# A change to a kernel

A Trainium2 kernel in raw Bass. Each change is traced through the code before it is run; then its result is given, and at the end why.

## The inputs

From the reference program:

~~~python
kernel_name = 'mk_seq_postln_d1_jaxref_r8_41ce86'
_drawn_inputs = setup_inputs
def setup_inputs(seed: int=0):
    np.random.seed(seed)
    _w = jnp.asarray
    def _L0_attn_setup():
        import jax, jax.numpy as jnp
        import numpy as np
        HEADS = 16
        DIM_HEAD = 64
        B, T, C = (4, 256, 128)
        def apply_rope(x):
            d = x.shape[-1]
            seq_len = x.shape[1]
            inv_freq = 1.0 / 10000.0 ** (jnp.arange(0, d, 2, dtype=jnp.float32) / d)
            pos = jnp.arange(seq_len, dtype=jnp.float32)
            ang = pos[:, None] * inv_freq[None, :]
            sin = jnp.sin(ang)[None]
            cos = jnp.cos(ang)[None]
            x1, x2 = (x[..., 0::2], x[..., 1::2])
            rot = jnp.stack([x1 * cos - x2 * sin, x1 * sin + x2 * cos], axis=-1)
            return rot.reshape(x.shape)
        key = jax.random.key(seed)
        ks = jax.random.split(key, 6)
        inner = HEADS * DIM_HEAD
        w = 0.02
        return {'x': jax.random.normal(ks[0], (B, T, C), dtype=jnp.float32), 'Wq': jax.random.normal(ks[1], (C, inner), dtype=jnp.float32) * w, 'Wk': jax.random.normal(ks[2], (C, inner), dtype=jnp.float32) * w, 'Wv': jax.random.normal(ks[3], (C, inner), dtype=jnp.float32) * w, 'Wo': jax.random.normal(ks[4], (inner, C), dtype=jnp.float32) * w, 'bo': jnp.zeros((C,), dtype=jnp.float32)}
    _L0_attn_in = _L0_attn_setup()
    def _L0_ffn_setup():
        import jax, jax.numpy as jnp
        import numpy as np
        B, S, H, E, K, I = (4, 256, 128, 8, 2, 512)
        GATE_EPS = 1e-06
        LN_EPS = 1e-05
        key = jax.random.key(seed)
        k0, k1, k2, k3 = jax.random.split(key, 4)
        x = jax.random.normal(k0, (B, S, H), jnp.float32)
        gate_w = jax.random.normal(k1, (E, H), jnp.float32) * np.float32(np.sqrt(2.0 / (H + E)))
        expert_bias = jnp.zeros((E,), jnp.float32)
        w_up = jax.random.normal(k2, (E, I, H), jnp.float32) * np.float32(np.sqrt(2.0 / (H + I)))
        w_down = jax.random.normal(k3, (E, H, I), jnp.float32) * np.float32(np.sqrt(2.0 / (H + I)))
        return {'x': x, 'gate_w': gate_w, 'expert_bias': expert_bias, 'w_up': w_up, 'w_down': w_down}
    _L0_ffn_in = _L0_ffn_setup()
    _d = {'L0_attn_x': _L0_attn_in['x'], 'L0_attn_Wq': _L0_attn_in['Wq'], 'L0_attn_Wk': _L0_attn_in['Wk'], 'L0_attn_Wv': _L0_attn_in['Wv'], 'L0_attn_Wo': _L0_attn_in['Wo'], 'L0_attn_bo': _L0_attn_in['bo'], 'L0_ffn_gate_w': _L0_ffn_in['gate_w'], 'L0_ffn_expert_bias': _L0_ffn_in['expert_bias'], 'L0_ffn_w_up': _L0_ffn_in['w_up'], 'L0_ffn_w_down': _L0_ffn_in['w_down']}
    _x0 = _d['L0_attn_x']
    _d['L0_attn_x'] = jax.random.normal(jax.random.fold_in(jax.random.key(seed), 1), (8, 512, 128), dtype=_x0.dtype)
    del _x0
    return _d
def setup_inputs(seed=0):
    import zlib
    import numpy as np
    out = dict(_drawn_inputs(seed))
    spreads = {'L0_attn_bo': (0.0, 0.1), 'L0_ffn_expert_bias': (0.0, 0.1)}
    factors = {'L0_attn_Wq': 8.0, 'L0_attn_Wk': 8.0}
    for name, (base, spread) in spreads.items():
        noise = np.random.default_rng([zlib.crc32(name.encode()), seed]).standard_normal(out[name].shape)
        drawn = base * np.exp(spread * noise) if base else spread * noise
        out[name] = jnp.asarray(drawn.astype(out[name].dtype))
    for name, factor in factors.items():
        out[name] = (out[name] * factor).astype(out[name].dtype)
    return out
~~~

## The kernel

This version passes the check below. Parts that the changes do not touch are left out, as marked.

~~~python
import concourse.bass as bass
from concourse import mybir
from contextlib import ExitStack
from itertools import accumulate
F32 = mybir.dt.float32
F32R = mybir.dt.float32r
ALU = mybir.AluOpType
ACT = mybir.ActivationFunctionType
AX = mybir.AxisListType
P = 128
B, T, C = 8, 512, 128
D = 64
HEADS = 16
PAIRS = HEADS // 2
E, I = 8, 512
QB = T // P
NT = B * QB
IB = I // P
UNITS = B * PAIRS
BLK = 2 * QB
ORDER = [(0, 3), (1, 3), (0, 2), (1, 2), (0, 0), (1, 0), (0, 1), (1, 1)]
GROUPS = [[3], [2, 0], [1]]
FIRST_OF = [0, 2, 6]
DONE_BY = [2, 6, 8]
# ... lines 25 to 29 left out
VS = 4
VBLOCKS = B * PAIRS // VS * QB
K = 2
def tiles_begun(batches):
    return (batches * T * K + E * (P - 1)) // P
TILES = tiles_begun(B)
TABLE = TILES + -TILES % 4
REGION = B * T + P
# ... lines 38 to 43 left out
EARLY = (FRONT * T * K - E * (P - 1)) // P
EARLY -= EARLY % GROUP
PARTS = ((0, QB // 2), (QB // 2, QB))
# ... lines 47 to 52 left out
LAST_ROW = Y0 + (B * T - LAST_ROWS) * K
# ... lines 54 to 59 left out
STATS_AT, NORM_AT, TURN_AT, LOGITS_AT, PICK_AT, CHOOSE_AT, RANK_AT, PLACE_AT = 1, 2, 3, 4, 5, 6, 7, 0
# ... lines 61 to 82 left out
POOL_NORMS, LAST_NORMS = (0, 0, 0, 1, 1, 1, 0, 0), QB - PARTS[1][0]
# ... lines 84 to 95 left out
def build_block(nc, xT_h, x_h, wqk_h, wv_h, wo_h, bo_h, cos_h, sin_h, gate_h, ebias_h, wup_h, wdown_h, xrows, yrows, turns, out_h):
    ctx = ExitStack()
    with ctx:
# ... lines 99 to 109 left out
        causal = sb("causal", [P, T])
        cos_t = sb("cos_t", [P, T])
        sin_t = sb("sin_t", [P, T])
# ... lines 113 to 127 left out
        x_next = sb("x_next", [P, T])
        x_hi, x_lo = ([sb(f"{n}{i}", [P, T], F32R) for i in range(2)] for n in ("x_hi", "x_lo"))
# ... lines 130 to 132 left out
        qk = [sb(f"qk{i}", [P, 2, T]) for i in range(2)]
        qT, kT = ([qk[i][:, which, :] for i in range(2)] for which in range(2))
# ... lines 135 to 138 left out
        turning = shared[:, 2 * QB * VS * P + PAIRS * P:2 * QB * VS * P + PAIRS * P + 4 * T].rearrange("p (i t) -> p i t", t=T)
        q_cos, q_rot, k_rot, k_even = (turning[:, i, :] for i in range(4))
        qk_rot = turning[:, 1:3, :]
        PT = [sb(f"PT{i}", [P, T // SQ, 2 * QB, SQ]) for i in range(2)]
        OT = [sb(f"OT{i}", [P, T]) for i in range(2)]
        Sm_of = {3: sb("Sm3", [P, 2, T]), 2: sb("Sm2", [P, 2, 3 * P]), 0: sb("Sm0", [P, 2, P]), 1: sb("Sm1", [P, 2, 2 * P])}
        Sm = [Sm_of[qb][:, h, :] for h, qb in ORDER]
        (Pr_all, turned_pr, k_odd), f_acc = in_turn(
            [("Pr_all", [P, QB * (QB + 1) * P], F32), ("turned_pr", [P, LANES, 2 * QB, SQ], F32), ("k_odd", [P, T], F32)],
            ("f_acc", [P, NT, C], F32))
        k_cos = [k_even, k_odd[:, :]]
        ends = list(accumulate((qb + 1) * P for h, qb in ORDER))
        Pr = [Pr_all[:, end - (qb + 1) * P:end] for end, (h, qb) in zip(ends, ORDER)]
        nmax = sb("nmax", [P, BLK])
        rsum = [sb(f"rsum{i}", [P, BLK]) for i in range(2)]
        rinv = sb("rinv", [P, BLK])
# ... lines 155 to 158 left out
        x1T = sb("x1T", [P, T])
# ... lines 160 to 176 left out
        sums = [sb(f"sums{i}", [P, LATE_SEGMENTS + LATE_SEGMENTS + 1]) for i in range(2)]
# ... lines 178 to 189 left out
        v_old, v_old_more = shared[:, 0:T], shared[:, T:2 * T]
        xt += [t[:, i * ROW:i * ROW + ROW] for t in (cos_t, sin_t, qT[1], v_old) for i in range(3)]
        xT = [sb(f"xT{i}", [P, P]) for i in range(4)]
        w_tile = [sb(f"w_tile{i}", [P, I]) for i in range(2)] + [qT[0], kT[0]]
# ... lines 194 to 200 left out
        ROOTS = [[(0, 0, HEAD)], [(0, HEAD, FRONT), (1, 0, HEAD)], [(0, FRONT, KNOWN), (1, HEAD, FRONT)],
# ... lines 202 to 204 left out
        token_id = causal[:, 0:LAST_ROWS]
        meets = [Sm_of[2][:, :, :].rearrange("p h n -> p (h n)")[:, i * LAST_ROWS:(i + 1) * LAST_ROWS] for i in range(DIRECT)]
        def root_at(norm, batch):
            at = 0
            for part in ROOTS:
                for n, first, end in part:
                    if n == norm and first <= batch < end:
                        return at + QB * (batch - first)
                    at += QB * (end - first)
        def roots_of(norm, first, end):
            return slice(root_at(norm, first), root_at(norm, first) + QB * (end - first))
        def part_roots(norm, part):
            at = root_at(norm, B - 1)
            return slice(at + PARTS[part][0], at + PARTS[part][1])
        def root_of(norm, i):
            at = root_at(norm, i // QB) + i % QB
            return rstd2[:, at:at + 1]
        S_all = ps("S_all", (P, 4, 512))
        SB = [S_all[:, i, :] for i in range(4)]
        TB = ps("TB", (P, 2, 512))
        AO = ps("AO", (P, 2, 512))
        AB, OB = AO[:, 0, :], AO[:, 1, :]
        def v_bank(block):
            return [SB[3][:, :], TB[:, 1, :], AB[:, :], OB[:, :]][block]
        def q_bank(u):
            return AB if u == 0 else OB if u == 1 else TB[:, 1, :]
        def k_bank(u):
            return SB[2] if u == 0 else TB[:, 0, :] if u == 1 else AB
        def o_bank(u):
# ... lines 234 to 241 stand in the diff
        def pt_block_rows(p, qb):
            return PT[p][:, LANES * qb:LANES * qb + LANES, 0:2 * qb + 2, :].rearrange("k a c s -> k c a s")
        def pt_rows(p, h, kb):
            return PT[p][:, LANES * kb:, 2 * kb + h, :]
        XB, HB, FB = [AB[:, 0:P], TB[:, 1, 0:P]], SB[0:3], [OB[:, 0:C], TB[:, 0, 0:C]]
        consts_in, rope_in, w0_in = sem("consts_in"), sem("rope_in"), sem("w0_in")
        zeros_set = sem("zeros_set")
        x_in = sem("x_in")
        x0_in, wv_in, x_next_in = sem("x0_in"), sem("wv_in"), sem("x_next_in")
        wv_high, wv_split = sem("wv_high"), sem("wv_split")
        wqk_in = [sem(f"wqk_in{i}") for i in range(PAIRS // 2)]
        w_high, w_split = sem("w_high"), sem("w_split")
        x_high, x_split = sem("x_high"), sem("x_split")
        wo_in = [sem("wo_in0"), sem("wo_in1")]
        pool_set = sem("pool_set")
        q_proj, k_proj, v_proj = sem("q_proj"), sem("k_proj"), sem("v_proj")
        q_read, k_read = sem("q_read"), sem("k_read")
        k_kept, swapped = sem("k_kept"), sem("swapped")
        q_ready, k_ready, v_ready = sem("q_ready"), sem("k_ready"), sem("v_ready")
        scored = sem("scored")
        maxed = sem("maxed")
# ... lines 263 to 267 left out
        pt_ready = sem("pt_ready")
# ... lines 269 to 287 left out
        tables_ready = sem("tables_ready")
# ... lines 289 to 318 left out
        def wait(eng, semaphore, count):
            if not isinstance(count, int) or count > 0:
                eng.wait_ge(semaphore, count)
# ... lines 322 to 326 left out
        def tiles(eng, emit, late=None):
# ... lines 328 to 331 left out
        def values(engine, table, at, n, limit):
            return nc.values_load_multi_w_load_instructions(table[0:1, bass.ds(at, n)], engines=[engine], min_val=0, max_val=limit)[1]
        def sent(b):
            return rows_sent[2] if b >= KNOWN else rows_sent[b % 2]
        def route_bank(b):
            return SB[3]
# ... lines 338 to 350 left out
        def _(sp):
            def attention_loads(u, p, n, batch, first, last):
                if first:
                    sp.dma_start(x_first[:, :], xT_h[:, 0:T]).then_inc(x0_in, 16)
# ... lines 355 to 362 left out
                if n == 0 and not last_batch(batch):
                    wait(sp, x_high, batch)
                    wait(sp, x_split, batch)
                    if batch == 1:
                        sp.wait_ge(v_proj, 3 * QB)
                    sp.dma_start(x_next[:, :], xT_h[:, bass.ds(batch * T + T, T)]).then_inc(x_next_in, 16)
                wait(sp, y_done, u - 1)
# ... lines 370 to 372 left out
                if n == 2 and not last_batch(batch):
                    load_x(batch + 1)
                if 1 <= u < 1 + E:
                    e = u - 1
                    sp.dma_start(wdown[:, e * IB:e * IB + IB, :], wdown_h[:, e * IB:e * IB + IB, :]).then_inc(w_in, 16)
                    sp.wait_ge(pad_set, 2)
                    sp.dma_start(xrows[SPARE + e * P:SPARE + e * P + P, :], pad_row(E + e)).then_inc(spare_sent, 16)
                if n == TURN_AT and batch > 0:
                    copy_rows(batch - 1)
                if u == CLEAR_AT:
                    for i in range(LAST_ROWS * K // P):
                        sp.dma_start(yrows[LAST_ROW + i * P:LAST_ROW + i * P + P, :], pad_rows[:, 0:C]).then_inc(cleared, 16)
                if u in EARLY_PLACES_AT:
                    sp.wait_ge(tables_ready, 1)
                    load_places(*EARLY_PLACES_AT[u])
                if u in EARLY_NUMBERS_AT:
                    of = EARLY_NUMBERS_AT[u]
# ... lines 390 to 401 stand in the diff
                        sp.wait_ge(pv_done, UNITS - VS)
                    if 4 in UP_AT[u]:
                        sp.wait_ge(wv_split, 2)
                    if 6 in UP_AT[u]:
                        sp.wait_ge(q_ready, UNITS)
                    load_up(UP_AT[u][0])
                    sp.wait_ge(maxed, BLK * u + BLK)
                    for e in UP_AT[u][1:]:
                        load_up(e)
            rows, experts = [], []
            def store_turned(u, p):
                sp.wait_ge(turned, 2 * u + 2)
                wait(sp, turns_in, LOADED * (u - 1))
                sp.dma_start(turns[p * P:p * P + P, :], turned_pr[:, :, :, :].rearrange("p b c s -> p (b c s)")).then_inc(stored, 16)
            def load_turned(u, p):
                sp.wait_ge(stored, 16 * (u + 1))
                wait(sp, pv_done, u - 1)
                squares = turns[p * P:p * P + P, :].rearrange("(a r) (b n) -> b r a n", r=SQ, b=LANES)
                for b in range(LANES):
                    sp.dma_start(PT[p][SQ * b:SQ * b + SQ, LANES * (QB - 1):, :, :].rearrange("k a c s -> k a (c s)"),
                                 squares[b]).then_inc(turns_in, 16)
            def swap(u, p):
                sp.wait_ge(k_read, u + 1)
                sp.wait_ge(q_read, u + 1)
                wait(sp, scored, BLK * (u - 1))
# ... lines 427 to 443 left out
            sp.wait_ge(tables_ready, 1)
            def load_y(b):
                for t in range(COMPLETE[b] - XT, COMPLETE[b]):
                    sp.wait_ge(ys_sent[t % XT], 16 * (t // XT + 1))
                y_v = yrows[Y0:Y0 + B * T * K, :].rearrange("(t p k) c -> p t (k c)", p=P, k=K)
                sp.dma_start(y_buf(b), y_v[:, QB * b:QB * b + QB, :]).then_inc(y_in[b], 16)
            def load_last(part):
# ... lines 451 to 453 left out
                y_v = yrows[Y0:Y0 + B * T * K, :].rearrange("(t p k) c -> p t (k c)", p=P, k=K)
# ... lines 455 to 465 left out
            def load_rows(t, s):
                if t == 8:
                    sp.wait_ge(scored, BLK * UNITS)
                    sp.wait_ge(k_ready, UNITS)
                    sp.wait_ge(q_read, UNITS)
                if t == XT - 3:
                    sp.wait_ge(pv_done, UNITS)
                wait(sp, x_tr, t - XT + 1)
                wait(sp, ys_sent[s], 16 * (t // XT))
                sp.dma_start(xt[s], xrows[bass.ds(rows[t], P), :]).then_inc(xt_in[s], 16)
            def load_weights(t):
                if t == 2:
                    sp.wait_ge(scored, BLK * (UNITS - 1))
                wait(sp, up_done, t - AHEAD + 1)
                sp.dma_start(w_tile[t % AHEAD][:, :], wup_h[:, bass.ds(experts[t] * I, I)]).then_inc(w_tile_in[t % AHEAD], 16)
            for t in range(TILES):
                if t == EARLY:
                    sp.wait_ge(tables_ready, 2)
# ... lines 484 to 498 left out
            def send_out(b):
                sp.wait_ge(normed2, b + 1)
                wait(sp, last_normed, sum(POOL_NORMS[:b + 1]))
# ... lines 502 to 511 left out
            half = NT - LAST_NORMS
            sp.wait_ge(normed2, B)
            sp.dma_start(out_v[:, NT - QB:half, :], f_acc[:, NT - QB:half, :]).then_inc(out_sent, 16)
            sp.wait_ge(end_normed, 1)
            sp.dma_start(out_v[:, half:NT, :], f_acc[:, half:NT, :]).then_inc(out_sent, 16)
            sp.wait_ge(out_sent, 16 * (B + 1))
        @block.gpsimd
        def _(pool):
            nc.gpsimd.memset(ident[:, :], 0.0).then_inc(pool_set, 1)
            nc.gpsimd.memset(causal[:, :], 0.0).then_inc(pool_set, 1)
# ... lines 522 to 538 left out
            nc.gpsimd.affine_select(out=causal[:, T - P:T], in_=causal[:, T - P:T], compare_op=ALU.is_ge, fill=NEG,
                                    base=0, pattern=[[-1, P]], channel_multiplier=1).then_inc(pool_set, 1)
            def rotate_q(u, p):
                pool.wait_ge(swapped, SWAPPED * (2 * u + 1 if u < PLAIN else u + PLAIN + 1))
                nc.gpsimd.tensor_tensor(qT[p][:, :], q_cos, qT[p][:, :], ALU.add).then_inc(q_ready, 1)
            def turn_k(u):
                pool.wait_ge(k_kept, u - PLAIN + 1)
                nc.gpsimd.tensor_tensor(k_rot, k_cos[u % 2], sin_t[:, :], ALU.mult)
                nc.gpsimd.tensor_tensor(k_cos[u % 2], k_cos[u % 2], cos_t[:, :], ALU.mult).then_inc(k_read, 1)
# ... lines 548 to 557 left out
            def split_values(i):
                half = slice(i * VS * P, (i + 1) * VS * P)
                pool.wait_ge(wv_in, 16)
                nc.gpsimd.tensor_copy(wv_parts[:, 0, half], wv[:, half]).then_inc(wv_high, 1)
                pool.wait_ge(wv_high, i + 1)
                nc.gpsimd.tensor_tensor(wv_parts[:, 1, half], wv[:, half], wv_parts[:, 0, half], ALU.subtract).then_inc(wv_split, 1)
            def norm_tile(b, i):
                if i == 0:
                    pool.wait_ge(refined, NEWTON * STEPS * (b + 1))
                    wait(pool, rows_sent[b % 2], 16 * QB * K * (b // 2))
# ... lines 568 to 571 left out
            def norm_half(b, half):
                for i in range(QB // 2 * half, QB // 2 * half + QB // 2):
                    norm_tile(b, i)
                if half == 1:
# ... lines 576 to 580 left out
            def refine_x1(b):
                pool.wait_ge(routed, ROUTE * b + SEED)
                for i in range(NEWTON):
                    step = NEWTON * STEPS * b + STEPS * i
                    wait(pool, refined, step)
# ... lines 586 to 619 left out
            def whole(t, half):
                done(nc.gpsimd.tensor_tensor(counted_t[:, :], next_row, region[:, :], ALU.subtract))
                done(nc.gpsimd.tensor_scalar(t[:, :], counted_t[:, :], 1.0 / P, half * (P / 2 - 0.5) / P, ALU.mult, ALU.add))
# ... lines 623 to 721 left out
            for choice, (step, count) in enumerate((
                    (maxed, BLK * u), (maxed, BLK * UNITS), (exped, BLK * UNITS), (pt_ready, 2 * UNITS), (pv_done, UNITS),
# ... lines 724 to 744 left out
            def space():
                wait(pool, spaced, spaces[0])
# ... lines 747 to 757 left out
        def _(pe):
            def project(bank, n, which, batch):
                at = (n % 2) * 2 * P + which * P
                if isinstance(batch, int) and batch == 0:
                    return nc.tensor.matmul(bank[:, :], w_stage[n // 2][:, at:at + P], x_first[:, :], start=True, stop=True)
                high, low = (wqk[:, n // 2, i, at:at + P] for i in range(2))
                nc.tensor.matmul(bank[:, :], high, x_hi[batch % 2][:, :], start=True, stop=False)
                nc.tensor.matmul(bank[:, :], low, x_hi[batch % 2][:, :], start=False, stop=False)
                return nc.tensor.matmul(bank[:, :], high, x_lo[batch % 2][:, :], start=False, stop=True)
            def inputs_ready(n, batch):
                if isinstance(batch, int) and batch == 0:
                    pe.wait_ge(w0_in if n == 0 else wqk_in[n // 2], 16)
                    pe.wait_ge(x0_in, 16)
                elif n == 0:
                    pe.wait_ge(w_split, PAIRS // 2)
                    pe.wait_ge(x_split, batch)
            def project_q(u, n, batch):
                inputs_ready(n, batch)
# ... lines 776 to 782 stand in the diff
                if u == 2:
                    pe.wait_ge(v_ready, 3)
                elif u == 3:
                    pe.wait_ge(k_kept, 1)
                elif u > 3:
                    pe.wait_ge(y_read, 2 * (u - 4) + 1)
                project(k_bank(u), n, 1, batch).then_inc(k_proj, 1)
            def project_v(block, bank=None):
                group, i = block // QB, block % QB
                tokens = slice(i * P, i * P + P)
                pairs = slice(group % 2 * VS * P, (group % 2 + 1) * VS * P)
                if bank is None:
                    bank = OB
                    u = block - QB + 1
                    if u == 1:
                        pe.wait_ge(v_ready, QB)
                    else:
                        pe.wait_ge(y_read, 2 * (u - 1))
                if group < 3:
                    x = x_first
                    if block == 0:
                        pe.wait_ge(wv_in, 16)
                    if group == 2:
                        x = x_next
                        pe.wait_ge(x_next_in, 16)
                    last = nc.tensor.matmul(bank, x[:, tokens], wv[:, pairs], start=True, stop=True)
                else:
                    if i == 0:
                        pe.wait_ge(x_split, group // 2)
                        pe.wait_ge(wv_split, 2)
                    high, low = x_hi[group // 2 % 2][:, tokens], x_lo[group // 2 % 2][:, tokens]
                    nc.tensor.matmul(bank, high, wv_parts[:, 0, pairs], start=True, stop=False)
                    nc.tensor.matmul(bank, high, wv_parts[:, 1, pairs], start=False, stop=False)
                    last = nc.tensor.matmul(bank, low, wv_parts[:, 0, pairs], start=False, stop=True)
                last.then_inc(v_proj, 1)
            def score(u, p, group):
                for i, qb in enumerate(GROUPS[group]):
# ... lines 820 to 826 stand in the diff
                if u == UNITS - 1 and group > 0:
# ... lines 828 to 840 stand in the diff
                        rows = Pr[ORDER.index((h, qb))][:, kb * P:kb * P + P]
                        last = nc.tensor.transpose(to[:, at:at + P], rows, ident[:, :])
                        at += P
                last.then_inc(transposed, 1)
            def attend(u, p):
                pe.wait_ge(v_ready, QB * (u // VS + 1))
                pe.wait_ge(turns_in, LOADED * (u + 1))
                if u < UNITS - 1:
                    pe.wait_ge(k_kept, min(u + 2, UNITS - PLAIN))
                    if u + 3 >= UNITS:
                        pe.wait_ge(y_read, 2 * (u - 1) + 1)
                for kb in reversed(range(QB)):
                    if kb == 2:
                        pe.wait_ge(pt_ready, 2 * u + 1)
                    if kb == 1:
                        pe.wait_ge(pt_ready, 2 * u + 2)
                    for h in range(2):
                        to = o_bank(u)[D * h:D * h + D, kb * P:T].rearrange("d (t s) -> d t s", s=SQ)
# ... lines 859 to 862 left out
            def project_out(u, p):
                pe.wait_ge(wo_in[p], 16 * (u // 2 + 1))
                pe.wait_ge(o_ready, u + 1)
                if u == UNITS - 1:
                    pe.wait_ge(pt_ready, 2 * UNITS)
                    pe.wait_ge(maxed, BLK * UNITS)
# ... lines 869 to 873 left out
                for i in range(QB):
                    for h in range(2):
                        half = slice(D * h, D * h + D)
                        last = nc.tensor.matmul(y_bank(u)[h][:, i * P:i * P + P], OT[p][half, i * P:i * P + P],
                                                wo[p][half, :], start=True, stop=True)
                last.then_inc(y_done, 1)
            def bank_free(b, u):
                if b == B - 1:
                    pe.wait_ge(y_read, 2 * UNITS)
                else:
                    pe.wait_ge(maxed, BLK * u + DONE_BY[1])
# ... lines 885 to 904 left out
            def warm_up():
                pe.wait_ge(zeros_set, 1)
                zeros = PT[0][:, 0, 0:LANES, :].rearrange("k c s -> k (c s)")
                for i in range(WARM):
                    nc.tensor.matmul(SB[0][:, 0:P], zeros, zeros, start=True, stop=True)
            def attention(u, p, n, batch, first, last):
                if first:
                    warm_up()
                    project_q(0, 0, 0)
                    project_k(0, 0, 0)
                    project_q(1, 1, 0)
                    project_k(1, 1, 0)
                    for block in range(QB - 1):
                        if block == 2:
                            pe.wait_ge(q_read, 1)
                        project_v(block, v_bank(block))
                    pe.wait_ge(pool_set, POOL_SET)
# ... lines 922 to 928 stand in the diff
                elif first:
                    pe.wait_ge(q_read, 2)
                    project_v(QB - 1, v_bank(QB - 1))
                    pe.wait_ge(k_read, 1)
                    pe.wait_ge(v_ready, 1)
                if batch > 0 and n == TURN_AT + 1:
                    pe.wait_ge(x1T_ready, batch)
                if batch > 0 and n == LOGITS_AT + 1:
                    pe.wait_ge(routed, ROUTE * (batch - 1) + LOGITS_READ)
                if batch > 1 and n == 0:
# ... lines 939 to 957 stand in the diff
                    logits(batch - 1, u)
                if batch > 0 and n == RANK_AT:
                    rank(batch - 1, u)
                if u == TABLE_AT:
                    turn_places(0, batch - 1, u)
                if not first:
                    attend(u - 1, 1 - p)
            def turn_places(n, b, u):
                pe.wait_ge(places_ready, n + 1)
                bank_free(b, u)
                nc.tensor.transpose(route_bank(b)[0:2, 0:P], places[:, :], ident[:, :]).then_inc(places_turned, 1)
            def transpose_x(t):
                pe.wait_ge(xt_in[t % XT], 16 * (t // XT + 1))
                nc.tensor.transpose(XB[t % 2], xt[t % XT][:, 0:C], ident[:, :]).then_inc(x_tr, 1)
            def up(t):
                if t < W_LOADS:
# ... lines 974 to 981 left out
            def down(t, e):
# ... lines 983 to 985 left out
                else:
                    wait(pe, y_ready, t - 1)
# ... lines 988 to 1032 left out
            def last_tables():
                pe.wait_ge(tables_ready, 2)
            tiles(pe, ffn, last_tables)
            down(TILES - 1, expert(TILES - 1))
            def add_direct(t):
# ... lines 1038 to 1042 left out
                for i in range(*PARTS[1]):
                    at = (i - PARTS[1][0]) * P
                    nc.tensor.matmul(SB[i][:, 0:C], meets[t - FIRST_DIRECT][:, at:at + P], ys[t % XT], start=(t == FIRST_DIRECT), stop=False)
            def add_choices(i, part):
# ... lines 1047 to 1049 left out
                nc.tensor.matmul(SB[i][:, 0:C], ident[:, :], y[:, i, 0:C], start=first, stop=False)
                nc.tensor.matmul(SB[i][:, 0:C], ident[:, :], y[:, i, C:K * C], start=False, stop=True).then_inc(last_summed, 1)
# ... lines 1052 to 1057 left out
        def _(act):
            nc.scalar.dma_start(w_stage[0][:, 0:2 * P], wqk_h[:, 0:2 * P]).then_inc(w0_in, 16)
            def copy_v(block, bank=None):
                group, i = block // QB, block % QB
                act.wait_ge(v_proj, block + 1)
                if i == 0:
                    wait(act, pv_done, VS * (group - 1))
                nc.scalar.activation(V[group % 2][:, i, :], OB if bank is None else bank, ACT.Copy).then_inc(v_ready, 1)
            def exp(u, p, j):
                g, (h, qb) = BLK * u + j, ORDER[j]
                group = [qb in members for members in GROUPS].index(True)
                act.wait_ge(maxed, g + 1)
                if group == 0:
                    wait(act, turned, 2 * (u - 1) + j + 1)
                elif j == FIRST_OF[group]:
                    wait(act, transposed, 2 * (u - 1) + group)
                if j == 0:
                    wait(act, inverted, u - 1)
                n = (qb + 1) * P
                nc.scalar.activation(Pr[j][:, 0:n], Sm[j], ACT.Exp, bias=nmax[:, j:j + 1], scale=-1.0,
                                     accum_out=rsum[p][:, h * QB + qb:h * QB + qb + 1]).then_inc(exped, 1)
            def copy_pt(u, p, group):
                act.wait_ge(transposed, 2 * u + group + (1 if u == UNITS - 1 else 0))
                if group == 1:
                    wait(act, pv_done, u - 1)
                source, at = turn_banks(u, group), 0
                for qb, blocks in turn_blocks(group):
                    n = len(blocks) * P
                    last = nc.scalar.activation(pt_block_rows(p, qb), source[:, at:at + n].rearrange("k (c a s) -> k c a s", a=LANES, s=SQ), ACT.Copy)
                    at += n
                last.then_inc(pt_ready, 1)
# ... lines 1089 to 1095 left out
            def copy_o(u, p):
                act.wait_ge(pv_done, u + 1)
                wait(act, y_done, u - 1)
# ... lines 1099 to 1102 left out
            def attention(u, p, n, batch, first, last):
                if first:
                    for block in range(QB):
                        copy_v(block, v_bank(block))
                if u >= 2:
                    copy_o(u - 2, p)
                if not first:
                    for j in range(FIRST_OF[2], BLK):
                        exp(u - 1, 1 - p, j)
                if n == HIGH_AT and not last_batch(batch):
                    act.wait_ge(x_next_in, 16 * (batch + 1))
                    wait(act, q_proj, PAIRS * batch)
                    nc.scalar.activation(x_hi[(batch + 1) % 2][:, :], x_next[:, :], ACT.Copy).then_inc(x_high, 1)
                if batch > 0 and n == PICK_AT:
                    exp_logits(batch - 1)
                exp(u, p, 0)
                exp(u, p, 1)
                if not first:
# ... lines 1121 to 1130 stand in the diff
                    exp(u, p, j)
            attention_units(attention)
            def copy_xT(t):
                act.wait_ge(x_tr, t + 1)
                nc.scalar.activation(xT[t % 4][:, :], XB[t % 2], ACT.Copy).then_inc(xT_ready, 1)
            def gelu(t):
                act.wait_ge(up_done, t + 1)
                nc.scalar.activation(hT[t % 3][:, :], HB[t % 3][:, :], ACT.Gelu).then_inc(gelu_done, 1)
            u = UNITS - 1
            for j in range(FIRST_OF[2], BLK):
                exp(u, 1, j)
            copy_pt(u, 1, 1)
            copy_pt(u, 1, 2)
            copy_xT(0)
            nc.scalar.activation(warm[:, :], eps_t[:, :], ACT.Gelu)
            copy_o(u, 1)
            copy_xT(1)
# ... lines 1148 to 1219 left out
        def _(dve):
# ... lines 1221 to 1226 left out
            def rope_q(u):
                dve.wait_ge(q_proj, u + 1)
                wait(dve, q_ready, u)
                bank = q_bank(u)
                nc.vector.tensor_tensor(q_cos, bank[:, :], cos_t[:, :], ALU.mult)
                nc.vector.tensor_tensor(q_rot, bank[:, :], sin_t[:, :], ALU.mult).then_inc(q_read, 1)
                if u < PLAIN:
                    dve.wait_ge(q_read, u + 1)
                    nc.vector.stream_shuffle(qT[u % 2], q_rot, swap).then_inc(swapped, SWAPPED)
            def second_k():
# ... lines 1237 to 1239 left out
                nc.vector.tensor_tensor(k_rot, bank[:, :], sin_t[:, :], ALU.mult).then_inc(k_read, 1)
                dve.wait_ge(k_read, 2)
                nc.vector.stream_shuffle(kT[1], k_rot, swap).then_inc(swapped, SWAPPED)
            def turn(u, h):
                dve.wait_ge(exped, BLK * u + h + 1)
                wait(dve, stored, 16 * u)
                nc.vector.transpose(turned_pr[:, :, h:2 * QB:2, :].rearrange("p b k s -> p k b s"),
                                    Pr[h].rearrange("p (k b s) -> p k b s", b=LANES, s=SQ)).then_inc(turned, 1)
            def first_k():
                dve.wait_ge(k_proj, 1)
                nc.vector.tensor_tensor(k_cos[0], SB[2][:, :], cos_t[:, :], ALU.mult)
                nc.vector.tensor_tensor(k_rot, SB[2][:, :], sin_t[:, :], ALU.mult).then_inc(k_read, 1)
                dve.wait_ge(k_read, 1)
                nc.vector.stream_shuffle(kT[0], k_rot, swap).then_inc(swapped, SWAPPED)
                dve.wait_ge(swapped, 2 * SWAPPED)
                nc.vector.tensor_tensor(kT[0][:, :], k_cos[0], kT[0][:, :], ALU.add).then_inc(k_ready, 1)
            def mask_max(u, j):
                h, qb = ORDER[j]
                group = [qb in members for members in GROUPS].index(True)
# ... lines 1259 to 1265 stand in the diff
                dve.wait_ge(exped, BLK * (u + 1))
                wait(dve, y_read, 2 * u)
                nc.vector.reciprocal(rinv[:, :], rsum[p][:, :]).then_inc(inverted, 1)
            def scale_y(u):
                dve.wait_ge(inverted, u + 1)
                dve.wait_ge(y_done, u + 1)
                if u % PAIRS == 0:
                    dve.wait_ge(x_set, u // PAIRS + 1)
                for h in range(2):
                    if h == 1:
                        dve.wait_ge(y_read, 2 * u + 1)
                    for i in range(QB):
                        tile = x_tile(u // PAIRS, i)
                        last = nc.vector.scalar_tensor_tensor(
                            out=tile, in0=y_bank(u)[h][:, i * P:i * P + P], scalar=rinv[:, h * QB + i:h * QB + i + 1], in1=tile,
                            op0=ALU.mult, op1=ALU.add)
# ... lines 1282 to 1286 left out
            def refine_root(b, i):
# ... lines 1288 to 1290 left out
                wait(dve, refined, done)
# ... lines 1292 to 1298 left out
            def normalize(b):
                dve.wait_ge(y_read, 2 * PAIRS * (b + 1))
                wait(dve, x1_ready, (QB + 1) * b)
# ... lines 1302 to 1331 left out
            def shift_logits(b):
# ... lines 1333 to 1335 left out
                wait(dve, gate_exp, b)
# ... lines 1337 to 1362 left out
            def count_before(b, tiles_):
                dve.wait_ge(ranked, b + 1)
                for i in tiles_:
                    dve.wait_ge(routed, ROUTE * b + 19 + i)
                    at = (QB + i) * E
                    nc.vector.tensor_tensor(before_n[:, i + 1, :], before_n[:, i, :], route_bank(b)[:, at:at + E], ALU.add).then_inc(routed, 1)
# ... lines 1369 to 1388 left out
            def write_slots(b):
# ... lines 1390 to 1392 left out
                wait(dve, rows_sent[b % 2], 16 * QB * K * (b // 2))
# ... lines 1394 to 1398 left out
            def whole(t, half):
                done(nc.vector.tensor_tensor(count[:, 0, :], next_row, region[:, :], ALU.subtract))
                done(nc.vector.tensor_scalar(t[:, :], count[:, 0, :], 1.0 / P, half * (P / 2 - 0.5) / P, ALU.mult, ALU.add))
# ... lines 1402 to 1416 left out
            def write_tables(n, bank, of):
                dve.wait_ge(places_turned, n + 1)
                nc.vector.tensor_copy(table_e[:, of], bank[0:2, of])
                nc.vector.tensor_copy(table_r[:, of], bank[0:2, of]).then_inc(tables_ready, 1)
# ... lines 1421 to 1445 left out
                write_tables(1, route_bank(B - 1), slice(EARLY, TABLE))
            def attention(u, p, n, batch, first, last):
                if first:
                    nc.vector.memset(PT[0][:, 0, 0:LANES, :], 0.0).then_inc(zeros_set, 1)
                    dve.wait_ge(rope_in, 16 * 2)
                    rope_q(0)
                    first_k()
                    rope_q(1)
                    for dst, eps in ((eps_t, LN_EPS), (eps_sum, 4 * LN_EPS), (eps_half, LN_EPS / 4)):
                        nc.vector.memset(dst[:, :], eps)
                    dve.wait_ge(pool_set, POOL_SET)
                mask_max(u, 0)
                mask_max(u, 1)
                if u == 0:
                    second_k()
                if u == 1:
# ... lines 1462 to 1472 stand in the diff
                    rope_q(u + 2)
                if batch > 1 and n == PLACE_AT:
                    place_rows(batch - 2)
                if batch > 0:
                    if n == STATS_AT:
                        normalize(batch - 1)
                        seed_root(batch - 1)
                    if n == LOGITS_AT:
                        dve.wait_ge(consts_in, 16 * 3)
                        read_logits(batch - 1)
                        shift_logits(batch - 1)
                    if n == PICK_AT:
                        mark_first(batch - 1)
                        drop_first(batch - 1)
                    if n == CHOOSE_AT:
                        mark_second(batch - 1)
                        choose(batch - 1)
                    if n == RANK_AT:
# ... lines 1491 to 1541 left out
            def seed_roots(part):
                at = root_at(ROOTS[part][0][0], ROOTS[part][0][1])
# ... lines 1544 to 1550 left out
                done(nc.vector.tensor_scalar(row_bits[:, 0:n], sd2[:, at:at + n].bitcast(I32), 1, None, ALU.arith_shift_right))
                done(nc.vector.tensor_scalar(rstd2[:, at:at + n].bitcast(I32), row_bits[:, 0:n], -1.0, ROOT_SEED, ALU.mult, ALU.add))
            def refine_roots(part):
                at = root_at(ROOTS[part][0][0], ROOTS[part][0][1])
                n = sum(QB * (end - first) for norm, first, end in ROOTS[part])
                old, root = root_f[:, 0:n], rstd2[:, at:at + n]
                for i in range(NEWTON):
                    done(nc.vector.tensor_tensor(old, root, root, ALU.mult))
                    done(nc.vector.scalar_tensor_tensor(out=old, in0=old, scalar=-0.5, in1=sd2[:, at:at + n], op0=ALU.mult, op1=ALU.mult))
# ... lines 1560 to 1576 left out
            def meet(t):
                i, token, token_f = t - FIRST_DIRECT, half_bits[:, 0:1], var_eps[:, 0:1]
                dve.wait_ge(xt_in[t % XT], 16 * (t // XT + 1))
                wait(dve, met, i)
# ... lines 1581 to 1639 left out
            def sum_of(i):
                return SB[i][:, 0:C]
# ... lines 1642 to 1678 left out
            dve.wait_ge(tables_ready, 2)
# ... lines 1680 to 1702 left out
def rope_tables():
    import numpy as np
    inv_freq = (np.float32(1.0) / np.float32(10000.0) ** (np.arange(0, D, 2, dtype=np.float32) / np.float32(D))).astype(np.float32)
    ang = (np.arange(T, dtype=np.float32)[None, :] * inv_freq[:, None]).astype(np.float32)
    sign = np.array([-1.0, 1.0], np.float32)[:, None]
    cos = np.tile(np.repeat(np.cos(ang), 2, axis=0), (2, 1))
    sin = np.tile((np.sin(ang)[:, None, :] * sign[::-1]).reshape(D, T), (2, 1))
    return np.ascontiguousarray(cos, np.float32), np.ascontiguousarray(sin, np.float32)
def kernel(**inputs):
# ... lines 1712 to 1716 left out
    x = a["attn_x"].reshape(B * T, C)
    wqk = np.stack([a[f"attn_W{n}"].reshape(C, PAIRS, P) for n in "qk"], axis=2)
    arrays = {
        "xT": x.T,
# ... lines 1721 to 1727 left out
        "gate": a["ffn_gate_w"].T,
        "ebias": np.broadcast_to(a["ffn_expert_bias"], (P, E)),
        "wup": a["ffn_w_up"].reshape(E * I, C).T,
# ... lines 1731 to 1736 left out
    args.append(nc.dram_tensor("yrows", (Y0 + B * T * K, C), F32, kind="Internal").ap())
    args.append(nc.dram_tensor("turns", (2 * P, 2 * T), F32, kind="Internal").ap())
    out = nc.dram_tensor("out_0", (B * T, C), F32, kind="ExternalOutput").ap()
    build_block(nc, *args, out)
    r = run_bass_kernel_spmd(nc, [arrays], core_ids=[0])
    return r.results[0]["out_0"].reshape(B, T, C)
~~~

## The check

Each version is built for the chip and then run in the instruction-level simulator with its race detector on. The run must end, and the outputs must be finite and agree with the reference within bounds. A version can fail by a data race, a semaphore race, a deadlock, NaN or inf, wrong values, a read of memory that it has not written, or a refusal by the build. The simulator fills memory that was never written with NaN and refuses most reads of bytes that still belong to an earlier tile.

## Change 1, to the kernel above

~~~diff
--- before.py
+++ after.py
@@ -234,8 +234,17 @@
             return TB[:, 0, :] if u == UNITS - 1 else AB
         def y_bank(u):
             return (SB[2], SB[3]) if u == UNITS - 1 else (AB, OB)
+        def apart(u):
+            return 0 < u < UNITS - 1
+        def score_bank(u, group, h):
+            if group == 2 and apart(u):
+                return TB[:, 0, 2 * P * h:2 * P * h + 2 * P]
+            return SB[2 * (group % 2) + h]
         def turn_banks(u, group):
-            two = TB if u < UNITS - 1 or group == 0 else S_all[:, 2 * group - 2:2 * group, :]
+            if u == UNITS - 1:
+                two = (TB, S_all[:, 0:2, :], S_all[:, 2:4, :])[group]
+            else:
+                two = TB if u == UNITS - 2 else S_all[:, 0:2, :]
             return two.rearrange("k b n -> k (b n)")
         def turn_blocks(group):
             return [(qb, [(h, kb) for kb in range(qb + 1) for h in range(2)]) for qb in GROUPS[group]]
@@ -390,12 +399,10 @@
                     experts.extend(values(mybir.EngineType.SP, tile_expert, of[0], of[1] - of[0], E - 1))
                 if not last:
                     store_turned(u, p)
-                if first:
+                if not last:
                     load_turned(u, p)
                 if u + 2 < UNITS:
                     swap(u + 2, p)
-                if not first and not last:
-                    load_turned(u, p)
                 if u in UP_AT:
                     sp.wait_ge(maxed, BLK * u + DONE_BY[0])
                     if 0 in UP_AT[u]:
@@ -776,7 +783,7 @@
                 if u == 2:
                     pe.wait_ge(v_ready, 2)
                 elif u > 2:
-                    pe.wait_ge(pt_ready, 2 * (u - 3) + 1)
+                    pe.wait_ge(q_read, u)
                 project(q_bank(u), n, 0, batch).then_inc(q_proj, 1)
             def project_k(u, n, batch):
                 inputs_ready(n, batch)
@@ -820,7 +827,7 @@
                     at = 3 * P * i
                     for h in range(2):
                         half = slice(D * h, D * h + D)
-                        nc.tensor.matmul(SB[2 * (group % 2) + h][:, at:at + (qb + 1) * P], qT[p][half, qb * P:qb * P + P],
+                        nc.tensor.matmul(score_bank(u, group, h)[:, at:at + (qb + 1) * P], qT[p][half, qb * P:qb * P + P],
                                          kT[p][half, 0:(qb + 1) * P], start=True, stop=True).then_inc(scored, 1)
             def transpose(u, p, group):
                 pe.wait_ge(exped, BLK * u + DONE_BY[group])
@@ -828,13 +835,14 @@
                     pe.wait_ge(maxed, BLK * UNITS)
                 elif group == 2:
                     pe.wait_ge(pt_ready, 2 * u + 1)
+                elif u == UNITS - 1:
+                    pe.wait_ge(pt_ready, 2 * u)
+                elif u == UNITS - 2:
+                    pe.wait_ge(maxed, BLK * (UNITS - 1))
+                    pe.wait_ge(q_read, UNITS)
+                    pe.wait_ge(tables_ready, 1)
                 else:
-                    wait(pe, pt_ready, 2 * u)
-                    pe.wait_ge(q_read, min(u + 3, UNITS))
-                    if u == 0:
-                        pe.wait_ge(k_read, 2)
-                    if u == UNITS - 2:
-                        pe.wait_ge(tables_ready, 1)
+                    pe.wait_ge(maxed, BLK * (u + 1) + DONE_BY[0])
                 to, at = turn_banks(u, group), 0
                 for qb, blocks in turn_blocks(group):
                     for h, kb in blocks:
@@ -922,7 +930,9 @@
                 second = ((n + 2) % PAIRS, batch + 1 if n >= PAIRS - 2 else batch)
                 pe.wait_ge(q_ready, u + 1)
                 pe.wait_ge(k_ready, u + 1)
-                wait(pe, maxed, BLK * u)
+                if u == 1:
+                    pe.wait_ge(maxed, BLK)
+                wait(pe, pt_ready, 2 * (u - 1))
                 score(u, p, 0)
                 if u >= 2:
                     project_out(u - 2, p)
@@ -939,19 +949,24 @@
                     pe.wait_ge(routed, ROUTE * (batch - 2) + RANKS_READ)
                 if u == TABLE_AT + 1:
                     pe.wait_ge(tables_ready, 1)
+                wait(pe, maxed, BLK * (u - 1) + DONE_BY[1])
                 score(u, p, 1)
-                pe.wait_ge(maxed, BLK * u + DONE_BY[0])
+                if u == 1:
+                    pe.wait_ge(k_read, 2)
+                elif apart(u):
+                    pe.wait_ge(maxed, BLK * u)
+                else:
+                    pe.wait_ge(maxed, BLK * u + DONE_BY[0])
                 score(u, p, 2)
                 if not first:
                     transpose(u - 1, 1 - p, 1)
                 if u + 2 < UNITS:
+                    project_q(u + 2, *second)
                     project_k(u + 2, *second)
+                if not first:
+                    transpose(u - 1, 1 - p, 2)
                 if 1 <= u <= VBLOCKS - QB:
                     project_v(QB + u - 1)
-                if u + 2 < UNITS:
-                    project_q(u + 2, *second)
-                if not first:
-                    transpose(u - 1, 1 - p, 2)
                 if batch > 0 and n == TURN_AT:
                     transpose_x1(batch - 1, u)
                 if batch > 0 and n == LOGITS_AT:
@@ -1121,10 +1136,10 @@
                     copy_pt(u - 1, 1 - p, 1)
                 if u + 2 < UNITS:
                     keep_k(u + 2)
+                if not first:
+                    copy_pt(u - 1, 1 - p, 2)
                 if 1 <= u <= VBLOCKS - QB:
                     copy_v(QB + u - 1)
-                if not first:
-                    copy_pt(u - 1, 1 - p, 2)
                 if batch > 0 and n == TURN_AT:
                     copy_x1T(batch - 1)
                 for j in range(FIRST_OF[1], FIRST_OF[2]):
@@ -1259,7 +1274,7 @@
                 n, at = (qb + 1) * P, 3 * P * GROUPS[group].index(qb)
                 dve.wait_ge(scored, BLK * u + (DONE_BY[group] if len(GROUPS[group]) > 1 else j + 1))
                 wait(dve, exped, BLK * (u - 1) + j + 1)
-                nc.vector.tensor_tensor_reduce(out=Sm[j], in0=SB[2 * (group % 2) + h][:, at:at + n], in1=causal[:, T - n:T],
+                nc.vector.tensor_tensor_reduce(out=Sm[j], in0=score_bank(u, group, h)[:, at:at + n], in1=causal[:, T - n:T],
                                                scale=-0.125, scalar=HUGE, op0=ALU.add, op1=ALU.min,
                                                accum_out=nmax[:, j:j + 1]).then_inc(maxed, 1)
             def invert(u, p):
@@ -1462,11 +1477,18 @@
                     rope_q(2)
                 if u >= 2:
                     scale_y(u - 2)
+                routes = batch > 0 and n in (TURN_AT, LOGITS_AT, RANK_AT)
+                if not first and not last and not routes:
+                    for h in range(2):
+                        turn(u, h)
                 for j in range(FIRST_OF[1], FIRST_OF[2]):
                     mask_max(u, j)
+                if not last and routes:
+                    for h in range(2):
+                        turn(u, h)
                 for j in range(FIRST_OF[2], BLK):
                     mask_max(u, j)
-                if not last:
+                if first:
                     for h in range(2):
                         turn(u, h)
                 if not first and u + 2 < UNITS:
~~~

### Trace

1. The diff in order.
 - `score_bank` puts group 2 scores of units 1..62 in `TB[:, 0, ...]`, head 0 at columns 0..255 and head 1 at 256..511.
 - `turn_banks` moves transposes of units 0..61 from TB to SB[0]/SB[1]; unit 62 keeps TB, and unit 63 keeps TB, SB0/1 and SB2/3 by group.
 - SP: `load_turned` now always precedes `swap`.
 - `project_q`: for u > 2 the wait is `q_read` u in place of `pt_ready`.
 - `score` writes `score_bank`.
 - `transpose` group 1 gets new waits on `maxed`, `q_read` and `tables_ready`.
 - PE `attention`: new waits before scores 0, 1 and 2; `project_q` and transpose group 2 move earlier.
 - ACT: `copy_pt(u-1, ., 2)` moves ahead of `copy_v`.
 - DVE: `mask_max` reads `score_bank`; `turn` moves earlier.

2. Extents. GROUPS[2] is [1], so a score is (qb+1)*P = 256 columns and `at` is 0. Two heads fill 512 fp32, one 2 KiB bank. Group 1 transposes are 6 + 2 = 8 blocks of 128, or 1024 columns, exactly two banks. Group 2 transposes are 4 blocks. Everything fits, and PE writes PSUM while DVE reads one PSUM input, which is legal.

3. Can score group 0 of unit u overwrite SB0/SB1 that still hold transposes? Iteration u-1 transposed unit u-2 there. The new wait `pt_ready` 2*(u-1) covers both copies of units 0..u-2. For u = 2 it is 2, unit 0 copied; for u = 40 it is 78; for u = 63 it is 124, units up to 61. At u = 1 unit 0 was not apart and its group 2 used SB0/SB1, closed by `maxed` 8.

4. Do transposes of unit u-1 overwrite SB0/SB1 before group 0 of unit u is read? `transpose(u-1, ., 1)` waits `maxed` 8*u + 2, which is both group 0 reductions of unit u. Group 2 transposes wait `pt_ready` 2*(u-1)+1, the copy of group 1. Closed.

5. Group 1 to SB2/SB3: for u = 5 the wait is `maxed` 8*4 + 6 = 38, so the four group 1 reductions of unit 4 are done. Routing use of SB3 has its `routed` waits printed in part; `rank` and `logits` bodies are left out.

6. TB bank 0 between units: at u = 1 `k_bank(1)` was TB0, read by `second_k`, and `k_read` 2 closes it. For u from 2 to 62 `maxed` 8*u says every reduction of unit u-1 is done. For unit 62's transposes into TB, `maxed` 8*63 and `q_read` 64 cover both TB0 and TB1. `project_q` uses TB1, another bank, and `q_read` u covers its previous reader. Closed between units.

7. Within a unit, do the two heads in TB0 meet the reader? PE issues head 0 and then head 1 back to back, each with `.then_inc(scored, 1)`: at u = 2 these raise `scored` to 23 and 24. The reader is `mask_max(u, 6)`, with `dve.wait_ge(scored, BLK * u + (DONE_BY[group] if len(GROUPS[group]) > 1 else j + 1))`. `len(GROUPS[2])` is 1, so j = 6 waits 16 + 7 = 23, head 0 only. DVE then reads TB0 columns 0..255 on all 128 partitions, while the matmul raising `scored` to 24 writes columns 256..511 of the same bank on the same partitions.

8. Does another wait order that matmul before the read? `wait(dve, exped, BLK * (u - 1) + j + 1)` is 15 at u = 2, a unit 1 exponential, which needs `maxed` of unit 1 and `transposed` 2, neither of them from unit 2. The j = 2..5 reductions wait `scored` 22. `turn(2, h)` waits `exped` 17 and 18, which need `maxed` of group 0, and `stored` 32, a store of unit 1. `scale_y(0)` waits `y_done` 1, issued by PE before score 1. None follows the head 1 matmul.

9. Does disjointness of the columns save it? The Trainium skill's PSUM page says any two engines on one bank and 32-partition quadrant collide, disjoint columns included, and that guarding must be by bank. Before the change head 0 and head 1 of group 2 were in SB[0] and SB[1], so `j + 1` was enough. Group 1, whose members share banks, has the `DONE_BY` wait; group 2 now shares a bank across heads and does not get it. The pair is unordered for units 1 to 62.

10. In time, DVE has four reductions to run before j = 6, while PE may issue group 2 right after group 1 once `maxed` 8*u is met. The actual overlap is therefore unlikely in many units. At u = 1 PE waits only `k_read` 2, likewise early. The lack of an ordering stays.

11. Is there a deadlock from the earlier `turn`? `turn(u, 0)` needs `exp(u, ., 0)`. ACT reaches it after `copy_o(u-2)` and the tail exponentials of u-1, which wait `transposed` 2*(u-2)+2, produced in PE iteration u-1. `turned` feeds `store_turned` only, and `stored` 16*u came from SP's previous iteration. `load_turned` before `swap` waits `pv_done` u-1, from iteration u-1. PE's `project_q(u+2)` waits `q_read` u+2, and DVE ran `rope_q(u+1)` at the end of iteration u-1. Transpose group 2 needs `copy_pt` group 1, which ACT runs after `exp(u, 0..1)`. No cycle.

12. ACT order: `copy_pt` group 2 before `copy_v` matches PE, which now transposes group 2 before `project_v`. Closed.

13. Weighing: bank recycling, deadlock and extents close. What stands is the head 1 matmul of group 2 against the head 0 reduction in TB bank 0, with nothing between them. Values would stay right if timing keeps them apart, so the forecast is a reported PSUM bank conflict, first at unit 1; the doubt is whether the detector judges by ordering or by actual overlap.

Verdict before the run: it fails with a data race (chance of passing: 27 in 100).

### Result

The version failed with a data race.

~~~text
PsumBankConflict: PSUM bank conflict (core 0): PE WRITE(TB) and the earlier PE WRITE(TB) both use PSUM bank 4, partitions 0-31, and nothing orders them: the earlier instruction is PE instruction #34 and engine PE is only synchronized with PE instructions through #25. PSUM collision: two Tensor Engine matmuls from different row tiles (stationary operands at SBUF partitions 0 and 64, tiling mode 64x128) write the same PSUM bank quadrant (partitions 0-127 and 0-127) without ordering. The PE array runs different row tiles of one tiling mode concurrently; on trn2 this is NRT error 1004 (PSUM_COLLISION) at 4 or more fp32 columns per matmul and silently wrong sums at 1-2 columns.
Prior Instruction I-4538 :  PE Matmult wait:S[k_read]>=2 out=[dt.float32@TB_set:[[1024, 128], [1, 256]]] in=[dt.float32@qk1_set+512:[[1024, 64], [1, 256]], dt.float32@qk1_set+128:[[1024, 64], [1, 128]]] start_tensor_calc=True stop_tensor_calc=True tile_size=(64, 128) tile_position=(0, 0)  update:S[scored]++1
Current Instruction I-4539 :  PE Matmult out=[dt.float32@TB_set+256:[[1024, 128], [1, 256]]] in=[dt.float32@qk1_set+66048:[[1024, 64], [1, 256]], dt.float32@qk1_set+65664:[[1024, 64], [1, 128]]] start_tensor_calc=True stop_tensor_calc=True tile_size=(64, 128) tile_position=(64, 0)  update:S[scored]++1
~~~

## Trying a fix

The message names two TensorE writes of TB bank 0: the head 0 score at SBUF partitions 0-63 and the head 1 score at 64-127, columns 0-255 and 256-511. `score` issues them back to back, and only head 0 carries a wait, `k_read` 2, so it is unit 1. Their row tiles may run together; queue order does not separate them. `score_bank` set this off by joining heads that had SB[0] and SB[1]. Steps 7 to 9 saw a second fault there: `mask_max(u, 6)` waits `scored` 8u + 7 and may read the bank during the head 1 write. The repair tried here orders both writes and holds that read until 8u + 8. Moving head 1 to TB[:, 1] would collide with `project_q`. `project_out` and the other score groups keep the heads in separate banks.

~~~diff
--- before.py
+++ after.py
@@ -828,4 +828,6 @@
                     for h in range(2):
                         half = slice(D * h, D * h + D)
+                        if h == 1 and group == 2 and apart(u):
+                            pe.wait_ge(scored, BLK * u + DONE_BY[1] + 1)
                         nc.tensor.matmul(score_bank(u, group, h)[:, at:at + (qb + 1) * P], qT[p][half, qb * P:qb * P + P],
                                          kT[p][half, 0:(qb + 1) * P], start=True, stop=True).then_inc(scored, 1)
@@ -1273,5 +1275,6 @@
                 group = [qb in members for members in GROUPS].index(True)
                 n, at = (qb + 1) * P, 3 * P * GROUPS[group].index(qb)
-                dve.wait_ge(scored, BLK * u + (DONE_BY[group] if len(GROUPS[group]) > 1 else j + 1))
+                shared_bank = len(GROUPS[group]) > 1 or group == 2 and apart(u)
+                dve.wait_ge(scored, BLK * u + (DONE_BY[group] if shared_bank else j + 1))
                 wait(dve, exped, BLK * (u - 1) + j + 1)
                 nc.vector.tensor_tensor_reduce(out=Sm[j], in0=score_bank(u, group, h)[:, at:at + n], in1=causal[:, T - n:T],
~~~

Head 0 raises `scored` to 8u + 7 on completion, and head 1 now starts only after that; DVE reads the bank only at 8u + 8. PE waits on an increment it has already issued, so no cycle arises. The next unit's `maxed` wait covers bank reuse. The remaining risk is a fault hidden behind this one: `project_q` now precedes `project_k`, and left-out waits may rely on the old order. That risk is moderate. Chance of passing: 77 in 100.

The patched version passed the check.

The run confirms that the two edits together clear the reported conflict, with no other fault after it; it was not on a chip. It does not show that either edit is enough alone, nor test the reader's hazard apart from the writers'. The patch cures the fault and keeps the change. It gives up the overlap of the two group 2 matmuls in units 1 to 62, and of the head 0 reduction with the head 1 matmul.

## Why change 1 failed

The rule that decides is in the message and on the Trainium skill's PSUM page: different row tiles may not write one bank and quadrant at the same time, and software must order them. Separate columns do not help. Before the change each head had its own bank, and that protected the same loop. A chip would be harmed: that page measures error 1004 at 4 or more fp32 columns.

The trace in hindsight. The outcome was reached by a wrong cause. Step 7 decided it: it saw both heads issued back to back into TB bank 0, but paired the head 1 matmul with the DVE reader and did not test it against the head 0 matmul. Step 13 then made that reader pair the one that stands, and it is not the reported pair. Unit 1 was right.

Step 9 holds for two engines. What it leaves out is the page's rule for two row tiles of the Tensor Engine alone, which decides here.

The trace's own hazard is real by the code: at unit 1 `mask_max` j = 6 waits `scored` 15 while head 1 raises it to 16. No run reported it. The patched version closes it, since that reduction now waits 16.

Step 1 is wrong that `transpose` for group 1 gets new waits on `q_read` and `tables_ready`. The old code already waited for `q_read` at `min(u + 3, UNITS)` and for `tables_ready` at `UNITS - 2`. Only the `maxed` waits for units before the last are new, and the `q_read` wait is dropped for units 0 to 61. Step 5 left the `logits` and `rank` bodies unseen. Step 11, "`turned` feeds `store_turned` only", is false: `exp` also has `wait(act, turned, 2 * (u - 1) + j + 1)` for group 0. That waits for the turns of the previous unit, so it adds no cycle. Its claim that `rope_q(u+1)` ran in iteration u-1 also misses u = 1, where `rope_q(2)` runs in iteration 1 itself.

To carry over. When a change moves two matmuls of different row tiles of one tiling mode, such as K = 64 slices at partitions 0 and 64, into one PSUM bank and quadrant, check the two Tensor Engine writes against each other before the reader: separate columns and back-to-back issue do not order different row tiles of one tiling mode.
